# A change to a kernel

A Trainium2 kernel in raw Bass. Each change is traced through the code before it is run; then its result is given, and at the end why.

## The inputs

From the reference program:

~~~python
kernel_name = 'mk_seq_preln_d1_jaxref_r8_8492e7'
~~~

The reference program's inputs, by name, type and shape:

~~~text
L0_attn_x: float32 [2, 1024, 128]
L0_attn_h_filter: float32 [4, 128]
L0_attn_g_filter: float32 [4, 128]
L0_attn_h_synth: float32 [4, 128]
L0_attn_g_synth: float32 [4, 128]
L0_attn_norm_gamma: float32 [128]
L0_attn_norm_beta: float32 [128]
L0_ffn_gate_w: float32 [16, 128]
L0_ffn_up_w: float32 [16, 512, 128]
L0_ffn_up_b: float32 [16, 512]
L0_ffn_gw: float32 [16, 512, 128]
L0_ffn_gb: float32 [16, 512]
L0_ffn_down_w: float32 [16, 128, 512]
L0_ffn_down_b: float32 [16, 128]
L0_ffn_sh_gate_w: float32 [256, 128]
L0_ffn_sh_up_w: float32 [256, 128]
L0_ffn_sh_down_w: float32 [128, 256]
~~~

## The kernel

This version passes the check below. Parts that the changes do not touch are left out, as marked.

~~~python
from contextlib import ExitStack
import concourse.bass as bass
from concourse import mybir
ALU = mybir.AluOpType
ACT = mybir.ActivationFunctionType
AX = mybir.AxisListType
F32 = mybir.dt.float32
F16 = mybir.dt.float16
BF16 = mybir.dt.bfloat16
I32 = mybir.dt.int32
U32 = mybir.dt.uint32
P = 128
LN_EPS = 1e-5
ATTN_EPS = 1e-6
HEAD = 8
def wavelet_attention_moe(nc, x, packed, weights, shared, down_b, out):
    NB, SEQ, C = x.shape
    TOK = NB * SEQ
    E, _, KINDS, FT, _ = weights.shape
    SHT = shared.shape[1] // KINDS
    CAP = -(-TOK * 2 // E)
    BLK = TOK // 256
    BPB = BLK // NB
    NT = TOK // P
    N1, N2 = SEQ // 2, SEQ // 4
    ROW = C + E
# ... lines 27 to 32 left out
    with ctx:
        ctx.enter_context(nc.allow_low_precision(reason="exact integers"))
        def sb(name, shape, dt=F32):
            return ctx.enter_context(nc.sbuf_tensor(name, shape, dt))
        def sem(name):
            return ctx.enter_context(nc.semaphore(name))
        bank = [ctx.enter_context(nc.psum_tensor(f"bank{i}", [P, 512], F32)) for i in range(8)]
        ident = sb("ident", [P, P])
        same8 = sb("same8", [P, P])
        same8_bf = sb("same8_bf", [P, P], BF16)
        earlier = sb("earlier", [P, P], BF16)
        pick = sb("pick", [P, 8])
        sel_lo = sb("sel_lo", [HI, P])
        token_no = sb("token_no", [P, 2 * P], F16)
        half_pow = sb("half_pow", [P, NT])
        consts = sb("consts", [P, packed.shape[1]])
        taps = consts[:, 0:16]
        gate_wT = consts[:, 16:32]
# ... lines 51 to 56 stand in the diff
        x_tok = sb("x_tok", [P, NT, C])
        x1 = sb("x1", [P, NT, C])
        hrow = sb("hrow", [P, NT, ROW])
        hT = sb("hT", [P, NT, P])
        wT = sb("wT", [P, E, KINDS, FT, P])
        area = sb("area", [P, 2048 + 4 * 514 + 2 * 516 + 2 * 514 * 2 + 4 * 258])
        at = [0]
        def carve(n, base=None):
            if base is not None:
                at[0] = base
            a = area[:, at[0]:at[0] + n]
            at[0] += n
            return a
        xn_tok = carve(2048, 0).rearrange("p (i c) -> p i c", i=NT)
        xp = carve(4 * 514).rearrange("p (r b n) -> p r b n", r=2, b=NB)
        l1p = carve(2 * 516).rearrange("p (b n) -> p b n", b=NB)
        h1p = carve(2 * 514).rearrange("p (b n) -> p b n", b=NB)
        r1p = carve(2 * 514).rearrange("p (b n) -> p b n", b=NB)
        h2p = carve(2 * 258).rearrange("p (b n) -> p b n", b=NB)
        ap_ = carve(2 * 258).rearrange("p (b n) -> p b n", b=NB)
        one_hi = carve(2048, 0).bitcast(F16).rearrange("p (n a e) -> p n a e", a=HI, e=8)
        one_lo = carve(2048).bitcast(F16).rearrange("p (n b e) -> p n b e", b=HI, e=8)
        sel = carve(5 * 256).rearrange("p (k n) -> p k n", k=5)
        sh_hid = carve(2 * 512).rearrange("p (t n) -> p t n", t=2)
        slot_i = carve(3 * 256).bitcast(I32).rearrange("p (k n) -> p k n", k=3)
        slot_h = carve(256).bitcast(F16).rearrange("p (k n) -> p k n", k=2)
        ext = carve(256)
        score2 = carve(256)
        gath = carve(GBUF * CH * ROW, 0).rearrange("p (s c r) -> p s c r", s=GBUF, c=CH)
        xselT = carve(2 * CAP, 4104).rearrange("p (s n) -> p s n", s=2)
        hidden = carve(2 * FT * CAP).rearrange("p (s j n) -> p s j n", s=2, j=FT)
        eo = carve(2 * CH * C).rearrange("p (s c d) -> p s c d", s=2, c=CH)
# ... lines 89 to 96 stand in the diff
        SGB = 1024 // CAP
        sgate_e = sgate[:, :, :].rearrange("p t n -> p (t n)").rearrange("p (s n) -> p s n", n=CAP)
        UP_BANKS = [bank[i] for i in (0, 1, 2, 6, 7)]
        def up_bank(q):
            return UP_BANKS[q % len(UP_BANKS)]
        stats = sb("stats", [P, NT, 6])
        small = sb("small", [P, 8, NT])
        zsum = sb("zsum", [P, 2])
        cnt = sb("cnt", [P, 4], BF16)
        ibits = sb("ibits", [P, 4], I32)
        rneed = sb("rneed", [P, 1])
        itab = sb("itab", [P, 32])
        itabT = sb("itabT", [HI, 256])
        rows = sb("rows", [P, 2, CH, 8], U32)
        s_x = [sem(f"s_x{b}") for b in range(NB)]
        s_db_in = sem("s_db_in")
        s_wT = [sem(f"s_wT{e}") for e in range(E)]
        s_shw = sem("s_shw")
        s_ident = sem("s_ident")
        s_pool = sem("s_pool")
        s_masks = sem("s_masks")
        s_diag = sem("s_diag")
        s_comb = sem("s_comb")
        s_xb = sem("s_xb")
# ... lines 121 to 149 stand in the diff
        s_score = sem("s_score")
        s_scT = sem("s_scT")
        s_hrow = sem("s_hrow")
        s_hstore = sem("s_hstore")
        s_cnt = sem("s_cnt")
        s_tot = sem("s_tot")
        s_shg = sem("s_shg")
        s_shu = sem("s_shu")
        s_shsil = sem("s_shsil")
        s_shhid = sem("s_shhid")
        s_shout = sem("s_shout")
# ... lines 161 to 174 left out
        s_xs = sem("s_xs")
        s_gu = sem("s_gu")
        s_sil = sem("s_sil")
        s_hid = sem("s_hid")
        s_dn = sem("s_dn")
        s_eb = sem("s_eb")
        s_eo = sem("s_eo")
        s_scat = sem("s_scat")
        s_dve = sem("s_dve")
        s_act = sem("s_act")
        x_v = x.rearrange("b (k p r) c -> p (b k) (r c)", p=P, r=2)
# ... lines 186 to 191 stand in the diff
            for at_step, do in plan.items():
                n, off = divmod(it - at_step, 6)
                if off == 0 and 0 <= n < NT // 4:
                    do(n)
        block = ctx.enter_context(nc.Block())
        @block.sync
        def _(sp):
            def load_x(b):
                sp.dma_start(x_tok[:, tiles(b), :].rearrange("p (k r) c -> p k (r c)", r=2),
                             x_v[:, b * BPB:(b + 1) * BPB, :]).then_inc(s_x[b], 16)
            load_x(0)
            sp.dma_start(consts[:, :], packed).then_inc(s_const, 16)
            load_x(1)
            sp.dma_start(sh_wT[:, :, :], shared).then_inc(s_shw, 16)
# ... lines 206 to 212 stand in the diff
            sp.dma_start(down_b_bc[:, :, :].rearrange("p e c -> p (e c)"),
                         down_b.rearrange("e c -> (e c)").partition_broadcast(P)).then_inc(s_db_in, 16)
            for n in range(NT // 4):
                sp.wait_ge(s_base, n + 1)
                sp.dma_start(out_v[:, 2 * n:2 * n + 2, :],
                             x1[:, 4 * n:4 * n + 4, :].rearrange("p (k r) c -> p k (r c)", r=2)).then_inc(s_store, 16)
            sp.wait_ge(s_hstore, 16 * NB)
            sp.wait_ge(s_store, 16 * (NT // 4))
            sp.wait_ge(s_scat, 16 * CH * E)
        @block.gpsimd
        def _(pool):
            step = [0]
            def link(ins):
                step[0] += 1
                ins.then_inc(s_pool, 1)
                pool.wait_ge(s_pool, step[0])
            link(pool.memset(ident[:, :], 0.0))
            pool.affine_select(out=ident[:, :], in_=ident[:, :], compare_op=ALU.not_equal, fill=1.0, base=0,
                               pattern=[[-1, P]], channel_multiplier=1).then_inc(s_ident, 1)
            pool.memset(half_pow[:, :], -0.5)
            pool.memset(xp[:, :, :, 0:1], 0.0)
            pool.memset(xp[:, :, :, N1 + 1:N1 + 2], 0.0)
            pool.memset(l1p[:, :, 0:1], 0.0)
            pool.memset(l1p[:, :, N1 + 1:N1 + 4], 0.0)
            for band, n in ((h1p, N1), (r1p, N1), (h2p, N2), (ap_, N2)):
                pool.memset(band[:, :, 0:1], 0.0)
                last = pool.memset(band[:, :, n + 1:n + 2], 0.0)
            last.then_inc(s_pad, 1)
            link(pool.memset(same8[:, :], 1.0))
            link(pool.affine_select(out=same8[:, :], in_=same8[:, :], compare_op=ALU.is_ge, fill=0.0, base=0,
                                    pattern=[[-8, 16], [0, 8]], channel_multiplier=1))
            link(pool.affine_select(out=same8[:, :], in_=same8[:, :], compare_op=ALU.is_ge, fill=0.0, base=7,
                                    pattern=[[8, 16], [0, 8]], channel_multiplier=-1))
            pool.tensor_copy(same8_bf[:, :], same8[:, :])
            pool.affine_select(out=earlier[:, :], in_=same8[:, :], compare_op=ALU.is_ge, fill=0.0, base=-1,
                               pattern=[[1, P]], channel_multiplier=-1)
            link(pool.memset(sel_lo[:, :], 1.0))
            link(pool.affine_select(out=sel_lo[:, :], in_=sel_lo[:, :], compare_op=ALU.is_ge, fill=0.0, base=0,
                                    pattern=[[1, P]], channel_multiplier=-8))
            link(pool.affine_select(out=sel_lo[:, :], in_=sel_lo[:, :], compare_op=ALU.is_ge, fill=0.0, base=7,
                                    pattern=[[-1, P]], channel_multiplier=8))
            pool.iota(token_no[:, :], pattern=[[1, 2], [256, BLK], [0, E]], base=0, channel_multiplier=2,
                      allow_small_or_imprecise_dtypes=True).then_inc(s_masks, 1)
            def rsqrt(n, w):
                pool.wait_ge(s_var, n + 1)
                v = small[:, 5, w]
                link(pool.tensor_scalar(v, v, LN_EPS, None, ALU.add))
                pool.tensor_tensor(small[:, 6, w], v, half_pow[:, w], ALU.pow).then_inc(s_rstd, 1)
# ... lines 261 to 271 stand in the diff
                    pool.wait_ge(s_eo, CH * (e - GBUF + 1))
                for c in range(CH):
                    pool.indirect_dma_start(out=gath[:, e % GBUF, c, :], out_offset=None, in_=h_rows[:, :],
                                            in_offset=bass.IndirectOffsetOnAxis(ap=rows[:, g, c, k:k + 1], axis=0),
                                            ).then_inc(s_gath[e % GBUF], 16)
            def scatter(e):
                g, k = divmod(e, 8)
                pool.wait_ge(s_eo, CH * (e + 1))
                if e == 0:
                    pool.wait_ge(s_store, 16 * (NT // 4))
                else:
                    pool.wait_ge(s_scat, 16 * CH * e)
                for c in range(CH):
                    pool.indirect_dma_start(out=out_rows, in_=eo[:, e % 2, c, :], in_offset=None,
                                            out_offset=bass.IndirectOffsetOnAxis(ap=rows[:, g, c, k:k + 1], axis=0),
                                            compute_op=ALU.add).then_inc(s_scat, 16)
            pool.wait_ge(s_rows, 1)
            pool.wait_ge(s_hstore, 16 * NB)
            for e in range(GBUF - 1):
                gather(e)
            for e in range(E):
                if e + GBUF - 1 < E:
                    gather(e + GBUF - 1)
                scatter(e)
        def weigh(act, e):
            act.wait_ge(s_eb, e + 1)
            for c in range(CH):
                act.activation(eo[:, e % 2, c, :], eo[:, e % 2, c, :], ACT.Copy,
# ... lines 300 to 324 stand in the diff
            act.copy(hrow[:, :, C:ROW].rearrange("p (k r) e -> p k r e", r=2),
                     sel[:, 0, :].rearrange("p (r e k) -> p k r e", r=2, e=E)).then_inc(s_hrow, 1)
            for n in range(4):
                for t in range(SHT):
                    act.wait_ge(s_shg, SHT * n + t + 1)
                    if n:
                        act.wait_ge(s_shhid, SHT * (n - 1) + t + 1)
                    act.activation(sgate[:, t, :], bank[t][:, :], ACT.Silu).then_inc(s_shsil, 1)
            for q in range(E * FT):
                e, j = divmod(q, FT)
                act.wait_ge(s_gu, q + 1)
                if q >= SGB:
                    act.wait_ge(s_hid, q - SGB + 1)
                act.activation(sgate_e[:, q % SGB, :], up_bank(q)[:, CAP:2 * CAP], ACT.Silu,
                               bias=biasT[:, 1, j, e:e + 1]).then_inc(s_sil, 1)
                if j == 2 and e > 0:
                    weigh(act, e - 1)
            weigh(act, E - 1)
        @block.vector
        def _(dve):
            step = [0]
            def link(ins):
# ... lines 347 to 355 stand in the diff
                dve.tensor_tensor(small[:, 2, w], v_e, v_o, ALU.add)
                link(dve.tensor_tensor(small[:, 0, w], m_e, m_o, ALU.add))
# ... lines 358 to 451 stand in the diff
            thr, cand, inc = ibits[:, 0:1], ibits[:, 1:2], ibits[:, 2:3]
            dve.memset(thr, 0)
            link(dve.memset(cand, 1 << (BITS - 1)))
            def shared_hid(n, t):
                dve.wait_ge(s_shsil, SHT * n + t + 1)
                dve.wait_ge(s_shu, SHT * n + t + 1)
                if n:
                    dve.wait_ge(s_shout, n)
                dve.tensor_tensor(sh_hid[:, t, :], bank[2 + t][:, :], sgate[:, t, :], ALU.mult).then_inc(s_shhid, 1)
            def shared_add(n):
                dve.wait_ge(s_shout, n + 1)
                dve.tensor_tensor(x1[:, 4 * n:4 * n + 4, :].rearrange("p i c -> p (i c)"), bank[4][:, :],
                                  x1[:, 4 * n:4 * n + 4, :].rearrange("p i c -> p (i c)"), ALU.add).then_inc(s_base, 1)
            for it in range(BITS):
                bit = BITS - 1 - it
                dve.tensor_scalar(junk[:, :], score2[:, :], cand.bitcast(F32), 0.0, ALU.is_ge, ALU.add,
# ... lines 468 to 470 left out
                link(dve.tensor_scalar(inc, bank[5][:, 511:512], float(CAP), float(1 << bit), ALU.is_ge, ALU.mult))
# ... lines 472 to 476 left out
            dve.tensor_scalar(gt, score2[:, :], thr_f, 0.0, ALU.is_gt, ALU.add, accum_out=cnt[:, 1:2])
            dve.tensor_scalar(eq, score2[:, :], thr_f, 0.0, ALU.is_equal, ALU.add,
                              accum_out=cnt[:, 2:3]).then_inc(s_cnt, 1)
            dve.wait_ge(s_cnt, BITS + 1)
            link(dve.tensor_tensor_scan(scan, eq, eq, 0.0, ALU.add, ALU.max))
            dve.wait_ge(s_tot, BITS + 1)
            link(dve.tensor_scalar(rneed[:, :], bank[5][:, 511:512], -1.0, float(CAP), ALU.mult, ALU.add))
            link(dve.scalar_tensor_tensor(eq, scan, rneed[:, :], eq, ALU.is_le, ALU.mult))
            dve.scalar_tensor_tensor(chosen, eq, 1.0, gt, ALU.mult, ALU.add, accum_out=cnt[:, 3:4]).then_inc(s_cnt, 1)
            dve.wait_ge(s_cnt, BITS + 2)
            link(dve.tensor_tensor_scan(scan, chosen, chosen, 0.0, ALU.add, ALU.max))
            dve.wait_ge(s_tot, BITS + 2)
            dve.scalar_tensor_tensor(pos, scan, bank[5][:, 511:512], chosen, ALU.add, ALU.mult).then_inc(s_pos, 1)
            dve.wait_ge(s_posT, 1)
            link(dve.tensor_scalar(slot_i[:, 0, :].rearrange("p (r k e) -> p r k e", r=2, k=BLK),
                                   bank[5][:, 0:256].rearrange("p (r e k) -> p r k e", r=2, k=BLK),
                                   -1.0, None, ALU.add))
# ... lines 494 to 501 left out
            dve.tensor_tensor(one_lo[:, :, :, :], one_lo[:, :, :, :],
                              token_no[:, :].rearrange("p (n e) -> p n e", e=8).unsqueeze(2).to_broadcast([P, 32, HI, 8]),
                              ALU.mult).then_inc(s_hot, 1)
            dve.wait_ge(s_tab, 1)
            link(dve.tensor_tensor(ext[:, :].rearrange("p (b e) -> p b e", e=8),
                                   bank[5][:, 0:256].rearrange("p (b e) -> p b e", e=8),
                                   pick[:, :].unsqueeze(1).to_broadcast([P, 32, 8]), ALU.mult))
            dve.tensor_reduce(itab[:, :], ext[:, :].rearrange("p (b e) -> p b e", e=8), AX.X, ALU.add).then_inc(s_itab, 1)
# ... lines 510 to 512 left out
            link(dve.tensor_tensor(ext[:, :].rearrange("p (g e a) -> p g e a", g=4, e=8),
                                   bank[5][:, 256:512].rearrange("p (g a e) -> p g e a", g=4, e=8),
                                   pick[:, :].unsqueeze(1).unsqueeze(1).to_broadcast([P, 4, 8, 8]), ALU.mult))
            dve.tensor_reduce(rows[:, :, :, :].rearrange("p g c e -> p (g c e)"),
                              ext[:, :].rearrange("p (m a) -> p m a", a=8), AX.X, ALU.add).then_inc(s_rows, 1)
# ... lines 518 to 522 left out
            def add_bias(e):
# ... lines 524 to 526 left out
                dve.tensor_tensor(eo[:, e % 2, :, :], bank[3 + e % 2][:, 0:CAP].rearrange("p (c d) -> p c d", c=CH),
                                  down_b_bc[:, e, :].unsqueeze(1).to_broadcast([P, CH, C]), ALU.add).then_inc(s_eb, 1)
            dve.wait_ge(s_db_in, 16)
            keep_x(0)
            for q in range(E * FT):
                e, j = divmod(q, FT)
                dve.wait_ge(s_sil, q + 1)
                if e >= 2:
                    dve.wait_ge(s_dn, e - 1)
                dve.scalar_tensor_tensor(hidden[:, e % 2, j, :], up_bank(q)[:, 0:CAP], biasT[:, 0, j, e:e + 1],
                                         sgate_e[:, q % SGB, :], ALU.add, ALU.mult).then_inc(s_hid, 1)
                if j == 1 and e > 0:
                    add_bias(e - 1)
                if j == 2 and e + 1 < E:
                    keep_x(e + 1)
            add_bias(E - 1)
        @block.tensor
        def _(pe):
# ... lines 545 to 628 stand in the diff
            last.then_inc(s_scT, 1)
            pe.wait_ge(s_masks, 1)
            def count(n, *pairs):
                pe.wait_ge(s_cnt, n)
                for k, (mask, col) in enumerate(pairs):
                    last = pe.matmul(bank[5][:, 511:512], mask[:, :], cnt[:, col:col + 1], start=(k == 0),
                                     stop=(k == len(pairs) - 1))
                last.then_inc(s_tot, 1)
            def shared_up(n, t, kind):
                if n:
                    pe.wait_ge(s_shhid, SHT * (n - 1) + t + 1)
                rhs = hT[:, 4 * n:4 * n + 4, :].rearrange("p i t -> p (i t)")
# ... lines 641 to 663 left out
            for r in range(2):
                last = pe.transpose(bank[5][:, r * P:(r + 1) * P], sel[:, 4, r:256:2], ident[:, :])
            last.then_inc(s_posT, 1)
            pe.wait_ge(s_hot, 1)
            for g in range(2):
                for i in range(NT):
                    n = 2 * i + g
                    last = pe.matmul(bank[5][:, g * P:(g + 1) * P], one_hi[:, n, :, :].rearrange("p a e -> p (a e)"),
                                     one_lo[:, n, :, :].rearrange("p b e -> p (b e)"), start=(i == 0), stop=(i == NT - 1))
            last.then_inc(s_tab, 1)
            pe.wait_ge(s_itab, 1)
            for g in range(2):
                last = pe.transpose(bank[5][0:HI, g * P:(g + 1) * P], itab[:, g * HI:(g + 1) * HI], ident[:, :])
# ... lines 677 to 679 left out
            def turn_x(e):
# ... lines 681 to 685 left out
                for c in range(CH):
                    last = pe.transpose(bank[5][:, c * P:(c + 1) * P], gath[:, e % GBUF, c, 0:C], ident[:, :])
                last.then_inc(s_xsT, 1)
            LAG = 3
            def down(q):
                e, j = divmod(q, FT)
# ... lines 692 to 694 left out
                for c in range(CH):
                    last = pe.matmul(bank[3 + e % 2][:, c * P:(c + 1) * P], hidden[:, e % 2, j, c * P:(c + 1) * P],
                                     wT[:, e, 2, j, :], start=(j == 0 and c == 0), stop=(j == FT - 1),
                                     skip_group_check=True)
# ... lines 699 to 702 left out
            for q in range(E * FT):
                e, j = divmod(q, FT)
# ... lines 705 to 719 left out
def _laid_out(inputs):
# ... lines 721 to 724 left out
    E, F, D = ffn("up_w").shape
    ft, sh = F // 128, ffn("sh_up_w").shape[0] // 128
    bias = [b.reshape(E, ft, 128).transpose(2, 1, 0).reshape(128, ft * E) for b in (ffn("up_b"), ffn("gb"))]
    packed = np.concatenate([attn(n).T for n in ("h_filter", "g_filter", "h_synth", "g_synth")]
                            + [ffn("gate_w").T] + bias
# ... lines 730 to 738 left out
def kernel(**inputs):
# ... lines 740 to 748 left out
    for i, (shape, dtype) in enumerate(_OUTS):
# ... lines 750 to 754 left out
~~~

## The check

Each version is built for the chip and then run in the instruction-level simulator with its race detector on. The run must end, and the outputs must be finite and agree with the reference within bounds. A version can fail by a data race, a semaphore race, a deadlock, NaN or inf, wrong values, a read of memory that it has not written, or a refusal by the build. The simulator fills memory that was never written with NaN and refuses most reads of bytes that still belong to an earlier tile.

## Change 1, to the kernel above

~~~diff
--- before.py
+++ after.py
@@ -51,6 +51,9 @@
         biasT = consts[:, 32:160].rearrange("p (k j e) -> p k j e", k=2, j=FT)
         gamma_bc = consts[:, 160:160 + C]
         beta_bc = consts[:, 160 + C:160 + 2 * C]
+        kvz = sb("kvz", [P, NB, C + C // HEAD])
+        rden = sb("rden", [P, NB, N2 // P, C // HEAD])
+        attn_tok = sb("attn_tok", [P, NB, N2 // P, C])
         comb = sb("comb", [P, 2, 3])
         diag = sb("diag", [P, 14, P])
         sh_wT = sb("sh_wT", [P, 6, P])
@@ -89,8 +92,7 @@
         flat_hT = hT[:, :, :].rearrange("p i t -> p (i t)")
         flat_hrow = hrow[:, :, :].rearrange("p i t -> p (i t)")
         l2f, expf, qf, vT = (flat_hT[:, 512 * k:512 * k + 512] for k in range(4))
-        kT, den = (flat_hrow[:, 512 * k:512 * k + 512] for k in range(2))
-        kvz = x1[:, 8:12, :].rearrange("p (z b) c -> p z b c", z=2)
+        kT = flat_hrow[:, 0:512]
         down_b_bc = x_tok
         junk = sb("junk", [P, 256], BF16)
         sgate = sb("sgate", [P, 2, 512])
@@ -121,29 +123,40 @@
         s_var = sem("s_var")
         s_rstd = sem("s_rstd")
         s_const = sem("s_const")
+        s_shift = sem("s_shift")
         s_pad = sem("s_pad")
-        s_xn = sem("s_xn")
+        s_xnv = sem("s_xnv")
+        s_xna = sem("s_xna")
+        s_h1 = sem("s_h1")
+        s_h1a = sem("s_h1a")
+        s_h1p = sem("s_h1p")
+        s_h2 = sem("s_h2")
+        s_vT = sem("s_vT")
+        s_kT = sem("s_kT")
+        s_attn = sem("s_attn")
+        s_attnT = sem("s_attnT")
+        s_apv = sem("s_apv")
+        s_apa = sem("s_apa")
+        s_up2h = sem("s_up2h")
+        s_up2 = sem("s_up2")
+        s_r1v = sem("s_r1v")
+        s_r1a = sem("s_r1a")
+        s_tn = sem("s_tn")
+        s_x1b = sem("s_x1b")
+        s_hnv = sem("s_hnv")
+        s_hna = sem("s_hna")
         s_xnT = sem("s_xnT")
         s_xp = sem("s_xp")
         s_l1 = sem("s_l1")
         s_l2 = sem("s_l2")
-        s_h1 = sem("s_h1")
-        s_h1e = sem("s_h1e")
-        s_h2 = sem("s_h2")
-        s_h2e = sem("s_h2e")
         s_exp = sem("s_exp")
         s_q = sem("s_q")
         s_qvT = sem("s_qvT")
-        s_qve = sem("s_qve")
         s_kv = sem("s_kv")
         s_kvm = sem("s_kvm")
         s_nd = sem("s_nd")
-        s_attn = sem("s_attn")
-        s_up2 = sem("s_up2")
-        s_r1 = sem("s_r1")
         s_up1 = sem("s_up1")
         s_t = sem("s_t")
-        s_hn = sem("s_hn")
         s_hTp = sem("s_hTp")
         s_hT = sem("s_hT")
         s_logit = sem("s_logit")
@@ -186,6 +199,11 @@
         out_v = out.rearrange("b (k p r) c -> p (b k) (r c)", p=P, r=2)
         out_rows = out.rearrange("b s c -> (b s) c")
         h_v = h_rows[:, :].rearrange("(k p r) c -> p k (r c)", p=P, r=2)
+        PHASE = ((1, 0), (0, 1), (1, 1), (0, 2))
+        TAPS = (((0, 0), (1, 1), (2, 2)), ((3, 1), (4, 2)))
+        def tap_sum(f, k):
+            return (taps[:, 8 + 4 * f:9 + 4 * f], comb[:, f, 2:3], taps[:, 11 + 4 * f:12 + 4 * f],
+                    comb[:, f, 0:1], comb[:, f, 1:2])[k]
         def tiles(b):
             return slice(b * NT // NB, (b + 1) * NT // NB)
         def fill(it, plan):
@@ -206,7 +224,8 @@
             for e in range(E):
                 sp.dma_start(wT[:, e, :, :, :], weights[e]).then_inc(s_wT[e], 16)
             for b in range(NB):
-                sp.wait_ge(s_hn, 2 * (b + 1))
+                sp.wait_ge(s_hnv, 2 * (b + 1))
+                sp.wait_ge(s_hna, 2 * (b + 1))
                 sp.wait_ge(s_hrow, 1)
                 sp.dma_start(h_v[:, b * BPB:(b + 1) * BPB, :],
                              hrow[:, tiles(b), :].rearrange("p (k r) c -> p k (r c)", r=2)).then_inc(s_hstore, 16)
@@ -261,11 +280,22 @@
             rsqrt(0, tiles(0))
             rsqrt(1, tiles(1))
             pool.wait_ge(s_const, 16)
-            pool.wait_ge(s_xn, 2 * NB)
+            pool.wait_ge(s_xp, 4)
+            acc, part = h1p[:, 1, 1:N1 + 1], sgate[:, 0, :]
+            for k, (r, o) in enumerate(PHASE):
+                dst = part if k else acc
+                link(pool.tensor_tensor(dst, xp[:, r, 1, o:o + N1], taps[:, 4 + k:5 + k].to_broadcast([P, N1]), ALU.mult))
+                if k:
+                    ins = pool.tensor_tensor(acc, acc, part, ALU.add)
+                    if k < 3:
+                        link(ins)
+            ins.then_inc(s_h1p, 1)
+            pool.wait_ge(s_xnv, NB)
+            pool.wait_ge(s_xna, NB)
             pool.tensor_tensor(x_tok[:, :, :], x_tok[:, :, :],
-                               beta_bc[:, :].unsqueeze(1).to_broadcast([P, NT, C]), ALU.add).then_inc(s_xb, 1)
+                               beta_bc.unsqueeze(1).to_broadcast([P, NT, C]), ALU.add).then_inc(s_xb, 1)
             for n in range(2, 6):
-                rsqrt(n, tiles(n % 2))
+                rsqrt(n, tiles(n // 2 - 1))
             def gather(e):
                 g, k = divmod(e, 8)
                 if e >= GBUF:
@@ -300,25 +330,56 @@
                                scale=gath[:, e % GBUF, c, C + e:C + e + 1]).then_inc(s_eo, 1)
         @block.scalar
         def _(act):
+            def diagonals(first, scales):
+                for k, scale in enumerate(scales):
+                    last = act.activation(diag[:, first + k, :], ident[:, :], ACT.Copy, scale=scale)
+                last.then_inc(s_diag, 1)
+            def norm_odd(n, b, dst, src, sem_done):
+                act.wait_ge(s_shift, n)
+                for i in range(b * NT // NB + 1, (b + 1) * NT // NB, 2):
+                    last = act.activation(dst(i), src(i), ACT.Identity, bias=small[:, 4, i:i + 1],
+                                          scale=small[:, 6, i:i + 1])
+                    if i % 4 == 3:
+                        last.then_inc(sem_done, 1)
+            act.wait_ge(s_ident, 1)
+            act.wait_ge(s_const, 16)
+            diagonals(0, [taps[:, 4 + k:5 + k] for k in range(4)])
+            for b in range(NB):
+                norm_odd(b + 1, b, lambda i: xn_tok[:, i, :], lambda i: x_tok[:, i, :], s_xna)
             act.wait_ge(s_pad, 1)
             for b in range(NB):
                 for r in range(2):
                     act.wait_ge(s_xnT, 2 * b + r + 1)
                     act.copy(xp[:, r, b, 1:N1 + 1], bank[2 * b + r][:, :]).then_inc(s_xp, 1)
-            for b in range(NB):
-                act.wait_ge(s_h1, b + 1)
-                act.copy(h1p[:, b, 1:N1 + 1], bank[b][:, :]).then_inc(s_h1e, 1)
-            act.wait_ge(s_h2, 1)
-            act.copy(h2p[:, :, 1:N2 + 1], bank[0][:, :].rearrange("p (b n) -> p b n", b=NB)).then_inc(s_h2e, 1)
+            act.wait_ge(s_comb, 1)
+            diagonals(9, [tap_sum(1, k) for k in range(5)])
+            diagonals(4, [tap_sum(0, k) for k in range(5)])
+            act.wait_ge(s_h1, 1)
+            act.copy(h1p[:, 0, 1:N1 + 1], bank[4][:, :]).then_inc(s_h1a, 1)
             act.wait_ge(s_l2, 1)
             act.activation(expf[:, :], l2f[:, :], ACT.Exp).then_inc(s_exp, 1)
             act.wait_ge(s_qvT, 1)
-            act.copy(vT[:, :], bank[1][:, :]).then_inc(s_qve, 1)
-            act.wait_ge(s_up2, 1)
-            act.copy(r1p[:, :, 2:N1 + 2:2], bank[5][:, :].rearrange("p (b n) -> p b n", b=NB)).then_inc(s_r1, 1)
-            for n in range(4):
+            act.copy(vT[:, :], bank[6][:, :]).then_inc(s_vT, 1)
+            act.wait_ge(s_qvT, 2)
+            act.copy(kT[:, :], bank[7][:, :]).then_inc(s_kT, 1)
+            act.wait_ge(s_attnT, 2)
+            act.copy(ap_[:, 1, 1:N2 + 1], bank[7][:, 0:N2]).then_inc(s_apa, 1)
+            for b in range(NB):
+                act.wait_ge(s_up2, b + 1)
+                act.copy(r1p[:, b, 2:N1 + 2:2], bank[5 + b][:, 0:N2]).then_inc(s_r1a, 1)
+            def keep_hT(n):
                 act.wait_ge(s_hTp, n + 1)
-                act.copy(hT[:, 4 * n:4 * n + 4, :].rearrange("p i t -> p (i t)"), bank[n][:, :]).then_inc(s_hT, 1)
+                act.copy(hT[:, 4 * n:4 * n + 4, :].rearrange("p i t -> p (i t)"), bank[6 + n % 2][:, :]).then_inc(s_hT, 1)
+            def psum_t(i):
+                return bank[i // 4][:, (i % 4) * P:(i % 4 + 1) * P]
+            norm_odd(3, 0, lambda i: x1[:, i, :], psum_t, s_tn)
+            norm_odd(4, 0, lambda i: hrow[:, i, 0:C], lambda i: x1[:, i, :], s_hna)
+            norm_odd(5, 1, lambda i: x1[:, i, :], psum_t, s_tn)
+            keep_hT(0)
+            keep_hT(1)
+            norm_odd(6, 1, lambda i: hrow[:, i, 0:C], lambda i: x1[:, i, :], s_hna)
+            keep_hT(2)
+            keep_hT(3)
             act.wait_ge(s_logit, 1)
             act.activation(sel[:, 0, :], bank[4][:, 0:256], ACT.Sigmoid).then_inc(s_score, 1)
             act.wait_ge(s_score, 1)
@@ -347,9 +408,12 @@
                 step[0] += 1
                 ins.then_inc(s_dve, 1)
                 dve.wait_ge(s_dve, step[0])
-            def norm_stats(src, w):
-                for i in range(w.start, w.stop):
-                    last = dve.bn_stats(stats[:, i, :], src[:, i, 0:C])
+            def row_stats(src, those):
+                for i in those:
+                    last = dve.bn_stats(stats[:, i, :], src(i))
+                return last
+            def norm_small(last, b):
+                w = tiles(b)
                 link(last)
                 m_e, v_e, m_o, v_o = (stats[:, w, k] for k in (1, 2, 4, 5))
                 dve.tensor_tensor(small[:, 1, w], m_e, m_o, ALU.subtract)
@@ -358,94 +422,117 @@
                 link(dve.scalar_tensor_tensor(small[:, 3, w], small[:, 1, w], 0.25, small[:, 1, w], ALU.mult, ALU.mult))
                 dve.scalar_tensor_tensor(small[:, 5, w], small[:, 2, w], 1.0 / C, small[:, 3, w],
                                          ALU.mult, ALU.add).then_inc(s_var, 1)
-            def norm_apply(dst, src, w, sem_done, n):
+            def norm_stats(src, b):
+                w = tiles(b)
+                norm_small(row_stats(src, range(w.start, w.stop)), b)
+            def norm_even(n, b, dst, src, sem_done=None):
+                w = tiles(b)
                 dve.wait_ge(s_rstd, n)
-                link(dve.scalar_tensor_tensor(small[:, 4, w], small[:, 0, w], -0.5, small[:, 6, w], ALU.mult, ALU.mult))
-                for i in range(w.start, w.stop):
-                    last = dve.tensor_scalar(dst[:, i, 0:C], src[:, i, :], small[:, 6, i:i + 1], small[:, 4, i:i + 1],
-                                             ALU.mult, ALU.add)
-                    if i % 4 == 3:
+                dve.scalar_tensor_tensor(small[:, 4, w], small[:, 0, w], -0.5, small[:, 6, w], ALU.mult,
+                                         ALU.mult).then_inc(s_shift, 1)
+                dve.wait_ge(s_shift, n)
+                for i in range(w.start, w.stop, 2):
+                    last = dve.tensor_scalar(dst(i), src(i), small[:, 6, i:i + 1], small[:, 4, i:i + 1], ALU.mult, ALU.add)
+                    if sem_done is not None and i % 4 == 2:
                         last.then_inc(sem_done, 1)
+                return last
             dve.wait_ge(s_ident, 1)
             dve.tensor_reduce(pick[:, :], ident[:, :].rearrange("p (a e) -> p e a", e=8), AX.X, ALU.add)
-            for b in range(NB):
-                dve.wait_ge(s_x[b], 16)
-                norm_stats(x_tok, tiles(b))
+            tok = lambda i: x_tok[:, i, :]
+            dve.wait_ge(s_x[0], 16)
+            norm_stats(tok, 0)
             dve.wait_ge(s_const, 16)
             syn = taps[:, 8:16].rearrange("p (f k) -> p f k", f=2)
             dve.tensor_tensor(comb[:, :, 0:1], syn[:, :, 0:1], syn[:, :, 1:2], ALU.add)
             dve.tensor_tensor(comb[:, :, 1:2], syn[:, :, 2:3], syn[:, :, 3:4], ALU.add)
-            link(dve.tensor_tensor(comb[:, :, 2:3], syn[:, :, 1:2], syn[:, :, 2:3], ALU.add))
-            for k in range(4):
-                dve.tensor_scalar(diag[:, k, :], ident[:, :], taps[:, 4 + k:5 + k], None, ALU.mult)
-            for f in range(2):
-                tap = [taps[:, 8 + 4 * f:9 + 4 * f], comb[:, f, 2:3], taps[:, 11 + 4 * f:12 + 4 * f],
-                       comb[:, f, 0:1], comb[:, f, 1:2]]
-                for k in range(5):
-                    last = dve.tensor_scalar(diag[:, 4 + 5 * f + k, :], ident[:, :], tap[k], None, ALU.mult)
-            last.then_inc(s_diag, 1)
-            for b in range(NB):
-                norm_apply(xn_tok, x_tok, tiles(b), s_xn, b + 1)
+            dve.tensor_tensor(comb[:, :, 2:3], syn[:, :, 1:2], syn[:, :, 2:3], ALU.add).then_inc(s_comb, 1)
+            norm_even(1, 0, lambda i: xn_tok[:, i, :], tok, s_xnv)
+            dve.wait_ge(s_x[1], 16)
+            norm_stats(tok, 1)
+            norm_even(2, 1, lambda i: xn_tok[:, i, :], tok, s_xnv)
             for b in range(NB):
                 dve.wait_ge(s_xp, 2 * b + 2)
                 dst = l1p[:, b, 1:N1 + 1]
-                link(dve.tensor_scalar(dst, xp[:, 1, b, 0:N1], taps[:, 0:1], None, ALU.mult))
-                for k, (r, o) in ((1, (0, 1)), (2, (1, 1)), (3, (0, 2))):
-                    ins = dve.scalar_tensor_tensor(dst, xp[:, r, b, o:o + N1], taps[:, k:k + 1], dst, ALU.mult, ALU.add)
+                for k, (r, o) in enumerate(PHASE):
+                    src = xp[:, r, b, o:o + N1]
+                    if k == 0:
+                        ins = dve.tensor_scalar(dst, src, taps[:, 0:1], None, ALU.mult)
+                    else:
+                        ins = dve.scalar_tensor_tensor(dst, src, taps[:, k:k + 1], dst, ALU.mult, ALU.add)
                     if k < 3:
                         link(ins)
                 ins.then_inc(s_l1, 1)
             dve.wait_ge(s_l1, NB)
-            l2 = l2f[:, :].rearrange("p (b n) -> p b n", b=NB)
-            link(dve.tensor_scalar(l2, l1p[:, :, 0:N1:2], taps[:, 0:1], None, ALU.mult))
-            for k in range(1, 4):
-                ins = dve.scalar_tensor_tensor(l2, l1p[:, :, k:k + N1:2], taps[:, k:k + 1], l2, ALU.mult, ALU.add)
-                if k < 3:
-                    link(ins)
-            ins.then_inc(s_l2, 1)
+            def level2(dst, t0):
+                link(dve.tensor_scalar(dst, l1p[:, :, 0:N1:2], taps[:, t0:t0 + 1], None, ALU.mult))
+                for k in range(1, 4):
+                    ins = dve.scalar_tensor_tensor(dst, l1p[:, :, k:k + N1:2], taps[:, t0 + k:t0 + k + 1], dst,
+                                                   ALU.mult, ALU.add)
+                    if k < 3:
+                        link(ins)
+                return ins
+            level2(l2f[:, :].rearrange("p (b n) -> p b n", b=NB), 0).then_inc(s_l2, 1)
             dve.wait_ge(s_l2, 1)
             link(dve.tensor_scalar(qf[:, :], l2f[:, :], 0.0, None, ALU.max))
             dve.wait_ge(s_exp, 1)
             dve.scalar_tensor_tensor(qf[:, :], expf[:, :], 1.0, qf[:, :], ALU.min, ALU.add).then_inc(s_q, 1)
             dve.wait_ge(s_q, 1)
             link(dve.tensor_reduce(zsum[:, :], qf[:, :].rearrange("p (b n) -> p b n", b=NB), AX.X, ALU.add))
-            dve.wait_ge(s_qvT, 2)
-            dve.tensor_copy(kT[:, :], bank[2][:, :]).then_inc(s_qve, 1)
             dve.wait_ge(s_masks, 1)
             for b in range(NB):
-                dve.tensor_scalar(kvz[:, 1, b, :], same8[:, :], zsum[:, b:b + 1], None, ALU.mult)
+                dve.tensor_scalar(kvz[:, b, C:], same8[:, 0:P:HEAD], zsum[:, b:b + 1], None, ALU.mult)
+            level2(h2p[:, :, 1:N2 + 1], 4).then_inc(s_h2, 1)
             dve.wait_ge(s_kv, 1)
-            dve.tensor_tensor(kvz[:, 0, :, :], bank[3][:, 0:256].rearrange("p (b n) -> p b n", b=NB),
+            dve.tensor_tensor(kvz[:, :, 0:C], bank[6][:, 0:256].rearrange("p (b n) -> p b n", b=NB),
                               same8[:, :].unsqueeze(1).to_broadcast([P, NB, P]), ALU.mult).then_inc(s_kvm, 1)
             dve.wait_ge(s_nd, 1)
-            link(dve.tensor_scalar(den[:, :], bank[1][:, :], ATTN_EPS, None, ALU.add))
-            link(dve.reciprocal(den[:, :], den[:, :]))
-            dve.tensor_tensor(ap_[:, :, 1:N2 + 1], bank[2][:, :].rearrange("p (b n) -> p b n", b=NB),
-                              den[:, :].rearrange("p (b n) -> p b n", b=NB), ALU.mult).then_inc(s_attn, 1)
-            dve.wait_ge(s_up2, 1)
-            dve.tensor_copy(r1p[:, :, 1:N1 + 1:2], bank[4][:, :].rearrange("p (b n) -> p b n", b=NB)).then_inc(s_r1, 1)
-            for n in range(4):
-                dve.wait_ge(s_up1, n + 1)
-                link(dve.tensor_tensor(x1[:, 4 * n:4 * n + 4, :].rearrange("p i c -> p (i c)"), bank[n][:, :],
-                                       xn_tok[:, 4 * n:4 * n + 4, :].rearrange("p i c -> p (i c)"), ALU.add))
-            dve.wait_ge(s_xb, 1)
-            for b in range(NB):
-                norm_stats(x1, tiles(b))
-            for b in range(NB):
+            nd = [bank[6 + b][:, 0:2 * (C + 16)].rearrange("p (t c) -> p t c", t=2) for b in range(NB)]
+            dve.tensor_scalar(rden[:, 0, :, :], nd[0][:, :, C:], ATTN_EPS, None, ALU.add)
+            link(dve.tensor_scalar(rden[:, 1, :, :], nd[1][:, :, C:], ATTN_EPS, None, ALU.add))
+            link(dve.reciprocal(rden[:, :, :, :], rden[:, :, :, :]))
+            for b in range(NB):
+                dve.tensor_tensor(attn_tok[:, b, :, :].rearrange("p t (h d) -> p t h d", d=HEAD),
+                                  nd[b][:, :, 0:C].rearrange("p t (h d) -> p t h d", d=HEAD),
+                                  rden[:, b, :, :].unsqueeze(3).to_broadcast([P, N2 // P, C // HEAD, HEAD]),
+                                  ALU.mult).then_inc(s_attn, 1)
+            dve.wait_ge(s_attnT, 1)
+            dve.tensor_copy(ap_[:, 0, 1:N2 + 1], bank[6][:, 0:N2]).then_inc(s_apv, 1)
+            dve.wait_ge(s_up2h, 1)
+            for b in range(NB):
+                dve.wait_ge((s_apv, s_apa)[b], 1)
+                dst = r1p[:, b, 1:N1 + 1:2]
+                for k, o in TAPS[0]:
+                    ins = dve.scalar_tensor_tensor(dst, ap_[:, b, o:o + N2], tap_sum(0, k),
+                                                   dst if k else bank[4][:, b * N2:(b + 1) * N2], ALU.mult, ALU.add)
+                    if k < 2:
+                        link(ins)
+                ins.then_inc(s_r1v, 1)
+            def psum_t(i):
+                return bank[i // 4][:, (i % 4) * P:(i % 4 + 1) * P]
+            def stats_t(b):
+                for n in (2 * b, 2 * b + 1):
+                    dve.wait_ge(s_up1, n + 1)
+                    last = row_stats(psum_t, range(4 * n, 4 * n + 4))
+                norm_small(last, b)
+            def block_out(b):
+                last = norm_even(3 + 2 * b, b, lambda i: x1[:, i, :], psum_t)
+                link(last)
+                dve.wait_ge(s_tn, 2 * b + 2)
+                if b == 0:
+                    dve.wait_ge(s_xb, 1)
                 w = tiles(b)
-                dve.wait_ge(s_rstd, 3 + b)
-                link(dve.tensor_scalar(small[:, 4, w], small[:, 0, w], 0.5, None, ALU.mult))
-                for i in range(w.start, w.stop):
-                    last = dve.scalar_tensor_tensor(x1[:, i, :], x1[:, i, :], small[:, 4, i:i + 1], gamma_bc[:, :],
-                                                    ALU.subtract, ALU.mult)
-                link(last)
-                for i in range(w.start, w.stop):
-                    last = dve.scalar_tensor_tensor(x1[:, i, :], x1[:, i, :], small[:, 6, i:i + 1], x_tok[:, i, :],
-                                                    ALU.mult, ALU.add)
-                link(last)
-                norm_stats(x1, w)
-            for b in range(NB):
-                norm_apply(hrow, x1, tiles(b), s_hn, 5 + b)
+                link(dve.tensor_tensor(x1[:, w, :], x1[:, w, :], gamma_bc.unsqueeze(1).to_broadcast([P, NT // NB, C]), ALU.mult))
+                dve.tensor_tensor(x1[:, w, :], x1[:, w, :], x_tok[:, w, :], ALU.add).then_inc(s_x1b, 1)
+                dve.wait_ge(s_x1b, b + 1)
+                norm_stats(lambda i: x1[:, i, :], b)
+            def features(b):
+                norm_even(4 + 2 * b, b, lambda i: hrow[:, i, 0:C], lambda i: x1[:, i, :], s_hnv)
+            stats_t(0)
+            block_out(0)
+            stats_t(1)
+            features(0)
+            block_out(1)
+            features(1)
             dve.wait_ge(s_scT, 1)
             link(dve.tensor_copy(score2[:, :].rearrange("p (t r) -> p r t", r=2),
                                  bank[5][:, 0:256].rearrange("p (r t) -> p r t", r=2)))
@@ -545,84 +632,123 @@
             pe.wait_ge(s_ident, 1)
             for b in range(NB):
                 for r in range(2):
-                    pe.wait_ge(s_xn, 2 * b + 2)
+                    pe.wait_ge((s_xnv, s_xna)[r], 2 * b + 2)
                     for k in range(BPB):
                         last = pe.transpose(bank[2 * b + r][:, k * P:(k + 1) * P], xn_tok[:, 2 * (b * BPB + k) + r, :],
                                             ident[:, :])
                     last.then_inc(s_xnT, 1)
             pe.wait_ge(s_diag, 1)
-            for b in range(NB):
-                pe.wait_ge(s_xp, 4)
-                for k, (r, o) in enumerate(((1, 0), (0, 1), (1, 1), (0, 2))):
-                    last = pe.matmul(bank[b][:, :], diag[:, k, :], xp[:, r, b, o:o + N1], start=(k == 0), stop=(k == 3))
-                last.then_inc(s_h1, 1)
-            pe.wait_ge(s_l1, NB)
-            pe.wait_ge(s_h1e, 1)
+            pe.wait_ge(s_xp, 2)
+            for k, (r, o) in enumerate(PHASE):
+                last = pe.matmul(bank[4][:, :], diag[:, k, :], xp[:, r, 0, o:o + N1], start=(k == 0), stop=(k == 3))
+            last.then_inc(s_h1, 1)
+            def place(n, t):
+                blk, par = divmod(4 * n + t, 2)
+                return blk // BPB, par, (blk % BPB) * P, bank[n][:, t * P:(t + 1) * P]
+            def add_xn(n):
+                pe.wait_ge(s_xp, 2 * (n // 2) + 2)
+                for t in range(4):
+                    b, par, m0, dst = place(n, t)
+                    pe.matmul(dst, xp[:, par, b, m0 + 1:m0 + 1 + P], ident[:, :], start=(t == 0), stop=False,
+                              skip_group_check=True)
+            def synth(n, those, band, d0):
+                for t in those:
+                    b, par, m0, dst = place(n, t)
+                    for k, o in TAPS[par]:
+                        last = pe.matmul(dst, band[:, b, m0 + o:m0 + o + P], diag[:, d0 + k, :], start=False,
+                                         stop=(d0 == 4 and o == 2), skip_group_check=True)
+                return last
+            def synth2_high(n, those=range(4)):
+                if n // 2 == 0:
+                    pe.wait_ge(s_h1a, 1)
+                else:
+                    pe.wait_ge(s_h1p, 1)
+                pe.wait_ge(s_diag, 2)
+                synth(n, those, h1p, 9)
+            def synth2_low(n):
+                pe.wait_ge(s_diag, 3)
+                pe.wait_ge(s_r1v, n // 2 + 1)
+                pe.wait_ge(s_r1a, n // 2 + 1)
+                synth(n, range(4), r1p, 4).then_inc(s_up1, 1)
+            add_xn(0)
+            add_xn(1)
+            synth2_high(0)
+            pe.wait_ge(s_l2, 1)
             for k in range(4):
-                last = pe.matmul(bank[0][:, :], diag[:, k, :], l1p[:, :, k:k + N1:2], start=(k == 0), stop=(k == 3))
-            last.then_inc(s_h2, 1)
-            pe.wait_ge(s_l2, 1)
-            pe.wait_ge(s_h1e, 2)
-            for k in range(4):
-                last = pe.transpose(bank[1][:, k * P:(k + 1) * P], l2f[:, k * P:(k + 1) * P], ident[:, :])
+                last = pe.transpose(bank[6][:, k * P:(k + 1) * P], l2f[:, k * P:(k + 1) * P], ident[:, :])
             last.then_inc(s_qvT, 1)
+            add_xn(2)
             pe.wait_ge(s_q, 1)
             for k in range(4):
-                last = pe.transpose(bank[2][:, k * P:(k + 1) * P], qf[:, k * P:(k + 1) * P], ident[:, :])
+                last = pe.transpose(bank[7][:, k * P:(k + 1) * P], qf[:, k * P:(k + 1) * P], ident[:, :])
             last.then_inc(s_qvT, 1)
-            pe.wait_ge(s_h2e, 1)
-            TAPS = ((0, ((0, 0), (1, 1), (2, 2))), (1, ((3, 1), (4, 2))))
-            for par, taps_of in TAPS:
-                for k, o in taps_of:
-                    pe.matmul(bank[4 + par][:, :], diag[:, 9 + k, :], h2p[:, :, o:o + N2], start=(k in (0, 3)), stop=False,
-                              skip_group_check=True)
-            pe.wait_ge(s_qve, 2)
+            add_xn(3)
+            pe.wait_ge(s_vT, 1)
+            pe.wait_ge(s_kT, 1)
             for b in range(NB):
                 for k in range(2):
                     o = (2 * b + k) * P
-                    last = pe.matmul(bank[3][:, b * P:(b + 1) * P], kT[:, o:o + P], vT[:, o:o + P],
+                    last = pe.matmul(bank[6][:, b * P:(b + 1) * P], kT[:, o:o + P], vT[:, o:o + P],
                                      start=(k == 0), stop=(k == 1))
             last.then_inc(s_kv, 1)
+            synth2_high(1, (0, 1))
             pe.wait_ge(s_kvm, 1)
             for b in range(NB):
-                o = slice(b * N2, (b + 1) * N2)
-                pe.matmul(bank[1][:, o], kvz[:, 1, b, :], qf[:, o], start=True, stop=True)
-                last = pe.matmul(bank[2][:, o], kvz[:, 0, b, :], qf[:, o], start=True, stop=True)
+                for t in range(2):
+                    o = (2 * b + t) * P
+                    last = pe.matmul(bank[6 + b][:, t * (C + 16):(t + 1) * (C + 16)], qf[:, o:o + P], kvz[:, b, :],
+                                     start=True, stop=True)
             last.then_inc(s_nd, 1)
-            pe.wait_ge(s_attn, 1)
-            for par, taps_of in TAPS:
-                for k, o in taps_of:
-                    last = pe.matmul(bank[4 + par][:, :], diag[:, 4 + k, :], ap_[:, :, o:o + N2], start=False,
+            pe.wait_ge(s_h2, 1)
+            for k, o in TAPS[0]:
+                last = pe.matmul(bank[4][:, :], diag[:, 9 + k, :], h2p[:, :, o:o + N2], start=(k == 0), stop=(o == 2))
+            last.then_inc(s_up2h, 1)
+            for b in range(NB):
+                pe.wait_ge(s_attn, b + 1)
+                for t in range(2):
+                    last = pe.transpose(bank[6 + b][:, t * P:(t + 1) * P], attn_tok[:, b, t, :], ident[:, :])
+                last.then_inc(s_attnT, 1)
+            pe.wait_ge(s_diag, 3)
+            for b in range(NB):
+                if b:
+                    pe.wait_ge(s_apv, 1)
+                for k, o in TAPS[1]:
+                    pe.matmul(bank[5 + b][:, 0:N2], diag[:, 9 + k, :], h2p[:, b, o:o + N2], start=(k == 3), stop=False,
+                              skip_group_check=True)
+                pe.wait_ge((s_apv, s_apa)[b], 1)
+                for k, o in TAPS[1]:
+                    last = pe.matmul(bank[5 + b][:, 0:N2], diag[:, 4 + k, :], ap_[:, b, o:o + N2], start=False,
                                      stop=(o == 2), skip_group_check=True)
-            last.then_inc(s_up2, 1)
-            def synth(n, band, d0, begin):
+                last.then_inc(s_up2, 1)
+            synth2_low(0)
+            synth2_high(1, (2, 3))
+            synth2_low(1)
+            for n in (2, 3):
+                synth2_high(n)
+                synth2_low(n)
+            def features_T(n):
+                pe.wait_ge(s_hnv, n + 1)
+                pe.wait_ge(s_hna, n + 1)
+                if n >= 2:
+                    pe.wait_ge(s_hT, n - 1)
                 for t in range(4):
-                    i = 4 * n + t
+                    last = pe.transpose(bank[6 + n % 2][:, t * P:(t + 1) * P], hrow[:, 4 * n + t, 0:C], ident[:, :])
+                last.then_inc(s_hTp, 1)
+            def router(n):
+                pe.wait_ge(s_hT, n + 1)
+                for i in range(4 * n, 4 * n + 4):
                     blk, par = divmod(i, 2)
-                    b, m0 = blk // BPB, (blk % BPB) * P
-                    for k, o in TAPS[par][1]:
-                        last = pe.matmul(bank[n][:, t * P:(t + 1) * P], band[:, b, m0 + o:m0 + o + P], diag[:, d0 + k, :],
-                                         start=(begin and t == 0 and k == 0), stop=(not begin and o == 2),
-                                         skip_group_check=True)
+                    o = par * P + blk
+                    last = pe.matmul(bank[4][:, o:par * P + P:BLK], hT[:, i, :], gate_wT, start=True, stop=True)
                 return last
-            for n in range(4):
-                synth(n, h1p, 9, True)
-            pe.wait_ge(s_r1, 2)
-            for n in range(4):
-                synth(n, r1p, 4, False).then_inc(s_up1, 1)
-            for n in range(4):
-                pe.wait_ge(s_hn, n + 1)
-                for t in range(4):
-                    last = pe.transpose(bank[n][:, t * P:(t + 1) * P], hrow[:, 4 * n + t, 0:C], ident[:, :])
-                last.then_inc(s_hTp, 1)
-            pe.wait_ge(s_r1, 2)
-            pe.wait_ge(s_const, 16)
-            for i in range(NT):
-                pe.wait_ge(s_hT, i // 4 + 1)
-                blk, par = divmod(i, 2)
-                o = par * P + blk
-                last = pe.matmul(bank[4][:, o:par * P + P:BLK], hT[:, i, :], gate_wT, start=True, stop=True)
-            last.then_inc(s_logit, 1)
+            features_T(0)
+            features_T(1)
+            router(0)
+            router(1)
+            features_T(2)
+            features_T(3)
+            router(2)
+            router(3).then_inc(s_logit, 1)
             pe.wait_ge(s_score, 1)
             for r in range(2):
                 last = pe.transpose(bank[5][:, r * P:(r + 1) * P], sel[:, 0, r * P:(r + 1) * P], ident[:, :])
~~~

### Trace

1. The diff in order.
   - New SBUF `kvz` [P,2,144], `rden`, `attn_tok`. `kvz` leaves `x1`; `den` goes.
   - New semaphores. `s_xn`, `s_hn`, `s_r1` and similar split into a DVE and an ACT half.
   - `PHASE`, `TAPS`, `tap_sum` become shared helpers.
   - SP waits `s_hnv` and `s_hna` before the `h_v` store.
   - Pool computes `h1p` batch 1 through `sgate[:, 0, :]`; its rsqrt order becomes `tiles(n // 2 - 1)`.
   - ACT builds `diag`, normalises odd tiles, and copies banks 4, 5, 6, 7.
   - DVE normalises even tiles, does level 2, a token-major attention division, and the even half of `r1p`.
   - PE adds xn into banks 0-3, uses banks 4-7 for the middle, and interleaves features and router.

2. Sizes. `half_pow` and the tile views fit TOK=2048, NT=16, SEQ=1024, BPB=4, N1=512, N2=256, C=128. The new buffers take 1152+256+2048 = 3456 bytes per partition. The dominant printed ones are `wT` 98304, `area` 32896, and `x_tok`/`x1`/`hrow`/`hT` about 33792; the printed total stays near 190 KB, well below the usable size. Some declarations are left out, but growth is small.

3. Does Pool add beta to `x_tok` too early, with `pool.wait_ge(s_xnv, NB)` at 2 although four increments come? Before it stands `pool.wait_ge(s_xp, 4)`. The fourth `s_xp` follows `s_xnT` 4, and PE's b=1 transposes wait `s_xnv` 4 and `s_xna` 4. Both batches' reads of `x_tok` have therefore finished.

4. Pool's `h1p`. k=0 writes `acc` and links; k=1 writes `part`, links, adds, links; k=3 ends with `s_h1p`. Every read of `acc` or `part` follows a link, and all operands are SBUF. `sgate` is next written by ACT's shared Silu, behind PE work that passed `s_h1p`. ACT writes only `h1p[:, 0]`. No overlap.

5. `diag` and `comb`. ACT's groups raise `s_diag` to 1 (0-3), 2 (9-13), 3 (4-8). PE uses diag 0-3 after 1, 9+k after 2, 4+k after 3. DVE itself reads `comb` in the `r1p` loop, long after linked later instructions completed. Closed by those links.

6. Banks 0-3, first part. `add_xn(0)` waits `s_xp` 2, so ACT has emptied banks 0 and 1; `add_xn(2)` waits 4. `start=(t == 0)` clears the bank's bits once, the other three column groups overwrite on clear bits, and `synth` then accumulates. n=1,t=2 gives blk 3, par 0, m0=384, matching tile 6. For n=2 the wait is `s_h1p`. Values are right.

7. Banks 4-7. Bank 4: h1, copied under `s_h1a`, then up2h after `synth2_high(0)` waited that. Bank 6: l2f transposes, `s_vT`, kv, `s_kvm`, nd, `s_attn` 1, attention transposes, `s_apv`, odd taps for b=1, `s_r1a` 2, features. Bank 7: qf transposes, `s_kT`, nd, `s_attn` 2, transposes, `s_apa`, features. Each reuse has the reader's semaphore in front. kv's second `start` clears bits only after the first group has ended.

8. Attention values. `lhsT=qf` [c, token], `kvz` [c,144], output columns t*144, at most 288. `same8[:, 0:P:HEAD]` times `zsum` gives 16 per-head denominators, and `rden` broadcasts them over 8. The division takes one PSUM input with a 3-dimensional free pattern, as the printed `pick` product does. `kvz`, `rden` and `attn_tok` are fully written before use.

9. `r1p`. DVE writes even positions from bank 4 after `s_up2h` and the matching `s_apv`/`s_apa`; ACT writes odd positions from banks 5 and 6 after `s_up2` 1 and 2. These are different banks. `synth2_low(n)` waits both at n//2+1.

10. Could the chain lock? DVE runs stats_t(0), block_out(0), stats_t(1), features(0), block_out(1), features(1), raising `s_var` to 3, 4, 5, 6. Pool serves tiles 0, 0, 1, 1 in that order. ACT's `norm_odd` waits `s_shift` 3, 4, 5 before `keep_hT(0)`, whose features_T(0) needs only `s_hnv` 1 and `s_hna` 1. `s_tn` reaches 2 then 4, where DVE waits. `features_T(2)` waits `s_hT` 1. No cycle.

11. The PSUM source of `norm_even(3, 0, ..., psum_t)` and `norm_odd(3, 0, ..., psum_t)`. `psum_t(i)` is `bank[i // 4]`, column block i%4. DVE increments `s_shift` to 3 and at once reads tiles 0, 2 (bank 0) and 4, 6 (bank 1). ACT waits for the same `s_shift` 3, then reads tiles 1, 3 (bank 0) and 5, 7 (bank 1). Does anything keep these apart? DVE waits `s_tn` only after its whole even loop and a link. ACT waits nothing from that loop. So tile 0 on DVE and tile 1 on ACT run together in bank 0, on all 128 partitions. Batch 1 repeats this in banks 2 and 3 at `s_shift` 5.

12. Do disjoint columns and reads save it? The Trainium skill (PSUM — Partial Sum Buffer) states that two engines in the same bank and quadrant collide at any address, ScalarE reads against VectorE reads included, with an error and wrong data. The new lines have nothing that separates the two engines. In the old code the parallel pairs printed, such as ACT on bank 5 and DVE on bank 4 for `r1p`, used different banks. The open point is whether the checker counts two reads as a conflict; no byte is written during the overlap.

13. Later `x1` and `hrow`. Odd tiles of `x1` from ACT are awaited through `s_tn`, and even tiles are linked. `small[:, 4]` and `small[:, 6]` are rewritten for n=4 after `s_tn` 2. `hrow` over `kT` follows kv on PE. `down_b_bc` over `x_tok` comes behind features(1). Closed.

14. Weighing: values, counts and buffers close. The one access left without an order is the ACT/DVE pair on banks 0 and 1 after `s_shift` 3, met on every schedule. A bank conflict is the forecast, with real doubt because both sides only read.

Verdict before the run: it fails with a data race (chance of passing: 44 in 100).

### Result

The version failed with a data race.

~~~text
PsumBankConflict: PSUM bank conflict (core 0): Activation READ(bank0) and the earlier DVE READ(bank0) both use PSUM bank 0, partitions 0-31, and nothing orders them: the earlier instruction is DVE instruction #90 and engine Activation is only synchronized with DVE instructions through #88.
Prior Instruction I-892 : DVE TensorScalarPtr out=[dt.float32@x1_set+256:[[2048, 128], [1, 128]]] in=[dt.float32@bank0_set+256:[[512, 128], [1, 128]], dt.float32@small_set+98:[[128, 128], [1, 1]], dt.float32@small_set+66:[[128, 128], [1, 1]]] op0=AluOpType.mult reverse0=False op1=AluOpType.add reverse1=False apply_transpose=False is_tensor_scalar_addr=False is_scalar_tensor_tensor=False is_tensor_tensor_scan=False negate_second_output=False 
Current Instruction I-458 : ACT Activation wait:S[s_shift]>=3 out=[dt.float32@x1_set+128:[[2048, 128], [1, 128]]] in=[dt.float32@bank0_set+128:[[512, 128], [1, 128]], dt.float32@small_set+65:[[128, 128], [1, 1]], dt.float32@small_set+97:[[128, 128], [1, 1]], 0] func=ActivationFunctionType.Identity 
~~~

## Trying a fix

Step 11 found it: I-892 is DVE's `norm_even(3, 0, ...)` on tile 2, I-458 ACT's `norm_odd(3, 0, ...)` on tile 1, both in bank 0; `s_shift` 3 covers DVE only through #88. ACT needs a completion count per bank, for batch 1 too.

~~~diff
--- before.py
+++ after.py
@@ -143,4 +143,5 @@
         s_r1a = sem("s_r1a")
         s_tn = sem("s_tn")
+        s_tev = sem("s_tev")
         s_x1b = sem("s_x1b")
         s_hnv = sem("s_hnv")
@@ -335,7 +336,9 @@
                     last = act.activation(diag[:, first + k, :], ident[:, :], ACT.Copy, scale=scale)
                 last.then_inc(s_diag, 1)
-            def norm_odd(n, b, dst, src, sem_done):
+            def norm_odd(n, b, dst, src, sem_done, bank_free=None):
                 act.wait_ge(s_shift, n)
                 for i in range(b * NT // NB + 1, (b + 1) * NT // NB, 2):
+                    if bank_free is not None and i % 4 == 1:
+                        act.wait_ge(bank_free, i // 4 + 1)
                     last = act.activation(dst(i), src(i), ACT.Identity, bias=small[:, 4, i:i + 1],
                                           scale=small[:, 6, i:i + 1])
@@ -373,7 +376,7 @@
             def psum_t(i):
                 return bank[i // 4][:, (i % 4) * P:(i % 4 + 1) * P]
-            norm_odd(3, 0, lambda i: x1[:, i, :], psum_t, s_tn)
+            norm_odd(3, 0, lambda i: x1[:, i, :], psum_t, s_tn, s_tev)
             norm_odd(4, 0, lambda i: hrow[:, i, 0:C], lambda i: x1[:, i, :], s_hna)
-            norm_odd(5, 1, lambda i: x1[:, i, :], psum_t, s_tn)
+            norm_odd(5, 1, lambda i: x1[:, i, :], psum_t, s_tn, s_tev)
             keep_hT(0)
             keep_hT(1)
@@ -516,6 +519,6 @@
                 norm_small(last, b)
             def block_out(b):
-                last = norm_even(3 + 2 * b, b, lambda i: x1[:, i, :], psum_t)
-                link(last)
+                norm_even(3 + 2 * b, b, lambda i: x1[:, i, :], psum_t, s_tev)
+                dve.wait_ge(s_tev, 2 * b + 2)
                 dve.wait_ge(s_tn, 2 * b + 2)
                 if b == 0:
~~~

`s_tev` rises after tiles 2, 6, 10 and 14, when DVE's last read of banks 0 to 3 is complete; ACT waits for 1 to 4 before each bank. DVE's own wait for 2 and then 4 replaces the link. DVE waits for nothing from ACT inside its even loop, so no cycle arises, and one semaphore is added. The remaining risk is a later fault in the features or router that this conflict hid. Chance of passing: 86 in 100.

The patched version passed the check.

The run confirms that a per-bank order before ACT's reads clears the conflict, in both batches together; neither batch was tried alone, and the patched version was not run on a chip. It cures the fault: the even/odd split stays, and only the overlap of the two engines within one bank goes, while ACT may read bank 0 beside DVE on bank 1. The added order is no wider than the rule asks.

## Why change 1 failed

The deciding rule stands in the Trainium skill's PSUM page: two engines that access one bank and quadrant at once collide even on disjoint columns, reads against reads included. On a chip the reads could raise a hardware error and return wrong data when they overlap. Before the change, DVE alone moved the synthesis sums from banks 0 to 3 into `x1` and normalised them from SBUF.

The trace in hindsight. The forecast was right; steps 11 and 12 decided it. Step 14 is false where it calls "the ACT/DVE pair on banks 0 and 1 after `s_shift` 3" the "one access left without an order": banks 2 and 3 after `s_shift` 5 repeat it, as step 11 had found, and the patched version orders those too. The result settles step 12's doubt: the checker counts two reads as a bank conflict. The buffer total of 3456 bytes and the `s_var` and `s_tn` sequences hold on recount.

To carry over. When a change lets two of TensorE, ACT and DVE work in PSUM at the same time, map each tile index to its bank and partitions, and check that no 32-partition quadrant of a bank goes to two engines without an order, even for reads of different columns.
